# A change to a kernel

A Trainium2 kernel in raw Bass for eight cores. Each change is traced through the code before it is run; then its result is given, and at the end why.

## The inputs

From the reference program:

~~~python
kernel_name = 'mk_sandwich_d2_jaxref_1024_98ed29'
~~~

The reference program's inputs, by name, type and shape, before any split over the cores:

~~~text
L0_attn_x: float32 [16, 2048, 1024]
L0_attn_wq: float32 [1024, 256]
L0_attn_bq: float32 [256]
L0_attn_wqc: float32 [256, 896]
L0_attn_bqc: float32 [896]
L0_attn_wqr: float32 [1024, 128]
L0_attn_bqr: float32 [128]
L0_attn_wkv: float32 [1024, 256]
L0_attn_bkv: float32 [256]
L0_attn_wkr: float32 [1024, 128]
L0_attn_bkr: float32 [128]
L0_attn_wkc: float32 [256, 896]
L0_attn_bkc: float32 [896]
L0_attn_wv: float32 [256, 1024]
L0_attn_bv: float32 [1024]
L0_attn_wo: float32 [1024, 1024]
L0_attn_bo: float32 [1024]
L0_ffn_W_fc: float32 [4096, 1024]
L0_ffn_ln_w: float32 [4096]
L0_ffn_ln_b: float32 [4096]
L0_ffn_W_proj: float32 [1024, 4096]
L1_attn_w_qkv: float32 [1024, 3072]
L1_attn_w_out: float32 [1024, 1024]
L1_attn_b_out: float32 [1024]
L1_attn_mask_logits: float32 [33]
L1_ffn_q_node_w: float32 [15, 1024]
L1_ffn_q_node_b: float32 [15]
L1_ffn_q_w1: float32 [16, 1024, 64]
L1_ffn_q_b1: float32 [16, 64]
L1_ffn_q_w2: float32 [16, 64, 1024]
L1_ffn_q_b2: float32 [16, 1024]
L1_ffn_k_node_w: float32 [15, 1024]
L1_ffn_k_node_b: float32 [15]
L1_ffn_k_w1: float32 [16, 1024, 64]
L1_ffn_k_b1: float32 [16, 64]
L1_ffn_k_w2: float32 [16, 64, 1024]
L1_ffn_k_b2: float32 [16, 1024]
L1_ffn_v_node_w: float32 [15, 1024]
L1_ffn_v_node_b: float32 [15]
L1_ffn_v_w1: float32 [16, 1024, 64]
L1_ffn_v_b1: float32 [16, 64]
L1_ffn_v_w2: float32 [16, 64, 1024]
L1_ffn_v_b2: float32 [16, 1024]
~~~

## The kernel

This version passes the check below. Parts that the changes do not touch are left out, as marked.

~~~python
import math
import numpy as np
from contextlib import ExitStack
import concourse.bass as bass
import concourse.mybir as mybir
from concourse.bass_utils import run_bass_kernel_spmd
F32 = mybir.dt.float32
BF16 = mybir.dt.bfloat16
AF = mybir.ActivationFunctionType
ALU = mybir.AluOpType
AX = mybir.AxisListType
P = 128
S = 2048
D = 1024
NT = 16
NQB = 4
# ... lines 17 to 20 left out
NSCR = 6
# ... lines 22 to 24 left out
STG_KB, PT_KB, QZ_KB, POST_KB = 145, 153, 159, 179
TRI_KB, E16_KB, ONEROW_KB, MX_KB = 191, 191.25, 191.53125, 191.78125
EC_KB, SUM_KB, REC_KB, ROW_KB, G_KB, NW_KB = 192, 194, 196, 197, 199, 203
ONES_KB = 205.5
ARENA_KB = 206
class Queue:
# ... lines 31 to 34 left out
        self.items = []
        self.seen = {}
    def put(self, fn, after=(), signal=True, landing=None):
        most = {}
        for sem, val in flat(after):
            if val > most.get(sem.name, (sem, 0))[1]:
                most[sem.name] = (sem, val)
        waits = []
        for name, tok in most.items():
            if self.seen.get(name, 0) < tok[1]:
                self.seen[name] = tok[1]
                waits.append(tok)
        if landing is not None:
            self.items.append((fn, waits, (landing.sem, 16)))
            landing.count += 16
            return (landing.sem, landing.count)
        if signal:
            self.count += 1
            self.items.append((fn, waits, (self.sem, 1)))
            return (self.sem, self.count)
        self.items.append((fn, waits, None))
        return None
    def run(self, e):
        for fn, waits, inc in self.items:
            last = None
            if waits and self.attach and fn is not None:
                last = waits[-1]
# ... lines 62 to 67 left out
            if last is not None:
                ins.wait_op(last[0], last[1], "sem-ge")
# ... lines 70 to 85 left out
        self.idx = idx
        self.free = []
        self.ready = 0.0
class Side:
    def __init__(self):
        self.gens = []
    def add(self, gen):
        self.gens.append(gen)
    def step(self, n=1):
        for _ in range(n):
            for _ in range(len(self.gens)):
# ... lines 97 to 102 left out
                if waits is not True:
                    break
class Ctx:
    def __init__(self, nc, stack):
# ... lines 107 to 112 left out
        self.gp = Queue(sem("gp"), True)
        self.sp = Queue(sem("sp"), True)
        self.nland = 0
        self.arena = stack.enter_context(
            nc.sbuf_tensor("arena", [P, int(ARENA_KB * 512)], BF16))
        self.cols = stack.enter_context(nc.sbuf_tensor("cols", [P, 448], F32))
# ... lines 119 to 121 left out
        self.bank = [Bank(i) for i in range(8)]
        self.side = Side()
# ... lines 124 to 127 left out
    def landing(self):
        self.nland += 1
        return Landing(self.stack.enter_context(self.nc.semaphore(f"dma{self.nland}")))
    def bf(self, kb, n, p0=0, p1=P):
        o = int(round(kb * 512))
        return self.arena[p0:p1, o:o + n]
    def f32(self, kb, n, p0=0, p1=P):
        o = int(round(kb * 512))
        return self.arena[p0:p1, o:o + 2 * n].bitcast(F32)
    def col(self, n):
        o = self.ncol
        self.ncol += n
        assert self.ncol <= 448
        return self.cols[:, o:o + n]
# ... lines 142 to 145 left out
    def ps(self, b, n=1):
        return self.pall[:, b * 512:(b + n) * 512]
    def psbf(self, b):
        return self.pall[:, b * 512:(b + 1) * 512].bitcast(BF16)
    def mm(self, out, lhsT, rhs, start, stop, after=(), signal=False):
        return self.pe.put(lambda e: e.matmul(out, lhsT, rhs, start=start, stop=stop),
                           after, signal)
    def tr(self, out, in_, ident, after=(), signal=False):
        def f(e):
            with self.nc.allow_low_precision(reason="bf16 transpose"):
                return e.transpose(out, in_, ident)
        return self.pe.put(f, after, signal)
    def activ(self, out, in_, func, bias=0.0, scale=1.0, after=()):
        return self.act.put(
            lambda e: e.activation(out, in_, func, bias=bias, scale=scale), after)
    def tt(self, q, out, a, b, op, after=()):
        return q.put(lambda e: e.tensor_tensor(out, a, b, op), after)
# ... lines 163 to 168 left out
    def stt(self, q, out, a, s, b, op0, op1, after=()):
        return q.put(lambda e: e.scalar_tensor_tensor(out, a, s, b, op0, op1), after)
    def copy(self, q, out, in_, after=()):
        return q.put(lambda e: e.tensor_copy(out, in_), after)
    def red(self, out, in_, op, after=(), absval=None):
# ... lines 174 to 176 left out
    def memset(self, q, ap, v, after=()):
        return q.put(lambda e: e.memset(ap, v), after)
    def dmat(self, out, in_, landing, after=()):
        return self.sp.put(lambda e: e.dma_start_transpose(out, in_), after,
                           landing=landing)
    def dma(self, out, in_, landing, after=(), q=None):
        return (q or self.sp).put(lambda e: e.dma_start(out=out, in_=in_), after,
                                  landing=landing)
# ... lines 185 to 188 left out
    def idle(self):
        self.tick(0.3, 1, 0 if self.side.gens else 1)
# ... lines 191 to 193 left out
    def pause(self, us):
        until = self.now + us
        while self.now < until:
            yield True
# ... lines 198 to 223 left out
def v3(ap, a, b):
    return ap.rearrange("p (a b) -> p a b", a=a)
# ... lines 226 to 362 left out
def emit_consts(k):
    d = k.d
    k.tri = k.bf(TRI_KB, 128)
# ... lines 366 to 369 left out
    k.rec = k.bf(REC_KB, 512)
# ... lines 371 to 373 left out
    k.i16 = k.col(16)
    k.epsneg = k.col(1)
    k.half = k.col(1)
    z = k.memset(k.gp, k.onerow, 0.0)
    t = [k.memset(k.gp, k.ones, 1.0), k.memset(k.gp, k.epsneg, -0.5),
         k.memset(k.gp, k.half, 0.5), k.memset(k.gp, k.rec, 0.0),
         k.memset(k.gp, k.brow, 0.0),
         k.memset(k.gp, k.onerow[0:1, :], 1.0, [z])]
    k.t_ones = t[-1]
    k.bias = {}
    for n in ("l0_bq", "l0_bkv", "l0_bqc", "l0_bkc", "l0_bqr", "l0_bkr",
              "l1f_q_b1", "l1f_k_b1", "l1f_v_b1", "l0f_lnw"):
        k.bias[n] = k.col(INPUTS[n][1])
    k.nb = k.col(1)[0:80, :]
    k.cnegs = [[k.col(1) for _ in range(NT)] for _ in range(NSEQ)]
    k.scr = [dict(st=k.col(12), ag=k.col(2), ve=k.col(1), rs=k.col(1)) for _ in range(NSCR)]
    k.nscr = 0
    k.xr = [k.f32(POST_KB + 4 * i, 1024) for i in range(2)]
    k.xrl = [k.landing() for _ in range(2)]
    k.xst = [k.landing() for _ in range(2)]
    k.xrfree = [[], []]
    k.xnb = [k.bf(POST_KB + 8 + 2 * i, 1024) for i in range(2)]
    k.xnbfree = [[], []]
    k.xnbl = [k.landing() for _ in range(2)]
    k.ntile = 0
    k.ntilex = 0
    k.XT = v3(k.bf(XT_KB, 8 * S), 8, S)
    k.K = v3(k.bf(K_KB, 8 * S), 8, S)
    k.Q = v3(k.bf(Q_KB, 8 * S), 8, S)
    k.V = k.bf(V_KB, 16 * 1040)
    k.WO = v3(k.bf(WO_KB, 8 * 1024), 8, 1024)
    k.zt = [None] * NT
    k.xrbusy = [False, False]
# ... lines 407 to 415 stand in the diff
    k.t_tri = [k.dma(k.tri, d["c_tri"], k.landing(), q=k.gp),
               k.dma(k.e16, d["c_e16"], k.landing(), q=k.gp)]
    k.t_mx = k.dma(k.mx, d["c_mx"], k.landing(), q=k.gp)
def land(k, name):
    if name not in k.l:
        k.l[name] = k.landing()
    return k.l[name]
def tile_rows(t):
    return slice(t * P, (t + 1) * P)
def load_resid(k, src, t, after):
    i = k.ntile % 2
    k.ntile += 1
    while k.xrbusy[i]:
        yield True
    k.xrbusy[i] = True
    tok = k.dma(k.xr[i], src[tile_rows(t), :], k.xrl[i], [after, k.xrfree[i]])
    return i, tok
def emit_stats(k, halves, after, scale=None):
    s = k.scr[k.nscr % NSCR]
    k.nscr += 1
    a = k.dve.put(lambda e: e.bn_stats(s["st"][:, 0:6], halves[0]), after)
    b = k.dve.put(lambda e: e.bn_stats(s["st"][:, 6:12], halves[1]), ())
    c = k.dve.put(lambda e: e.bn_aggr(s["ag"], s["st"]), [a, b])
    if scale is None:
        e_ = k.ts(k.dve, s["ve"], s["ag"][:, 1:2], EPS, None, ALU.add, after=c)
    else:
        f = k.ts(k.dve, s["ve"], s["ag"][:, 1:2], scale, scale, ALU.mult, ALU.mult,
                 after=c)
        e_ = k.ts(k.dve, s["ve"], s["ve"], EPS, None, ALU.add, after=f)
    r = k.tt(k.gp, s["rs"], s["ve"], k.epsneg, ALU.pow, after=[e_, k.t_ones])
    return s, c, r
def emit_norm_tile(k, src, src_tok, t, xt_free, xout, lo=None):
    s, c, r = emit_stats(k, (src[:, 0:512], src[:, 512:1024]), src_tok)
    yield from k.pause(3.0)
# ... lines 450 to 452 left out
    a = k.ts(k.dve, xnb, src, s["ag"][:, 0:1], s["rs"], ALU.subtract, ALU.mult,
             after=[c, r, k.xnbfree[j]])
    done = [a]
    if lo is not None:
        done.append(lo["emit"](src, s, xnb, a))
    yield
    w = k.dmat(k.XT[:, :, tile_rows(t)], xnb, k.xnbl[j], [a, xt_free])
    k.xnbfree[j] = [w]
    if lo is not None:
        lo["tr"](t)
    xout[t] = w
    return done
def emit_post(k, ps, ps_tok, banks_give, t, xi, x_tok, seq, xt_free, xout, lo=None):
    s, c, r = emit_stats(k, (ps[:, 0:512], ps[:, 512:1024]), ps_tok)
    yield from k.pause(3.0)
    z = k.xr[xi]
    cn = k.cnegs[seq][t]
    a = k.stt(k.dve, z, ps, s["rs"], z, ALU.mult, ALU.add, after=[r, x_tok])
    banks_give(a)
    m = k.stt(k.dve, cn, s["ag"][:, 0:1], s["rs"], cn, ALU.mult, ALU.add, after=[c, r])
    st = k.dma(k.d["z"][seq][tile_rows(t), :], z, k.xst[xi], [a])
    k.zt[t] = st
    yield
    done = yield from emit_norm_tile(k, z, a, t, xt_free, xout, lo)
    k.xrfree[xi] = [st] + done
    k.xrbusy[xi] = False
# ... lines 479 to 485 stand in the diff
    sl = [[land(k, f"sum{i}{j}") for j in range(2)] for i in range(2)]
    steps = []
    for qb in range(NQB):
        for c in range(8):
            nk = 4 * qb + 4 if causal else 16
            for kt in range(nk):
                off = max(0, kt - 4 * qb) * 128 if causal else 0
                steps.append((qb, c, kt, off, kt == nk - 1))
    sbank = [(k.bank[0], k.bank[1]), (k.bank[2], k.bank[3])]
    k.ob = [k.bank[4], k.bank[5]]
    pt_free = k.zone.setdefault("pt", [[], [], []])
    stg_free = k.zone.setdefault("stg", [[], []])
    sum_toks = []
    state = {"npair": 0, "sum_toks": [], "evac": [], "late": None}
    k.zone.setdefault("sum", [])
    k.zone.setdefault("rec", [])
    k.zone["rec_used"] = False
    p_tok = {}
    def emit_s(i):
        qb, c, kt, off, last = steps[i]
        s = sbank[i % 2]
        n = 512 - off
        for h in range(2):
            lhs = k.K[64 * h:64 * h + 64, c, kt * 128:(kt + 1) * 128]
            rhs = k.Q[64 * h:64 * h + 64, c, qb * 512 + off:(qb + 1) * 512]
            out = k.ps(s[h].idx)[:, off:512]
            tok = k.mm(out, lhs, rhs, True, True,
                       [s[h].free, q_tok(qb), k_tok] if True else (), h == 1)
        k.last_qk = tok
        j = i % 3
        src = v3(k.ps(s[0].idx, 2), 2, 512)[:, :, off:512]
        dst = pt[j][:, :, off:512]
        e = k.activ(dst, src, AF.Exp, bias=bias_of(qb, c), scale=0.125,
# ... lines 519 to 529 stand in the diff
        vb = kt * 1040 + c * 130
        for h in range(2):
            ob = k.ob[h]
            tok = k.mm(k.ps(ob.idx)[:, off:512],
                       k.V[:, vb + 2 * h:vb + 2 * h + 128], pt[j][:, h, off:512],
                       kt == 0, last,
                       [p_tok[i], v_tok] + ([ob.free] if kt == 0 else []), h == 1)
        pt_free[j] = [tok]
        if not last:
# ... lines 539 to 545 stand in the diff
        swap_banks()
        qs = slice(qb * 512, (qb + 1) * 512)
        a = k.copy(k.gp, k.Q[0:64, c, qs], stg[par][0:64, 0:512], [w0])
        b = k.copy(k.dve, k.Q[64:128, c, qs], stg[par][64:128, 512:1024], [w1])
        s0 = k.dma(sums[2 * c:2 * c + 1, :], stg[par][64:65, 0:512], sl[par][0],
                   [w0, k.zone["sum"]])
        s1 = k.dma(sums[2 * c + 1:2 * c + 2, :], stg[par][63:64, 512:1024], sl[par][1],
                   [w1])
        stg_free[par] = [a, b, s0, s1]
# ... lines 555 to 561 stand in the diff
        ready = [b for b in k.xpool if b.ready <= k.now]
        if len(ready) < 2 or k.want:
            return
        for b in k.ob:
# ... lines 566 to 594 stand in the diff
        emit_recip()
    k.zone["vfree"] = [pt_free[j][0] for j in range(3)]
def emit_finish_qb(k, qb, r, evac, w_tok, load_src, load_after, seq, xt_free, xout,
# ... lines 598 to 604 stand in the diff
                   [r, b.free, k.t_ec, k.t_ones], True)
        yield
        o = k.tt(k.dve, k.Q[:, c, qs], k.Q[:, c, qs], k.ps(b.idx), ALU.mult,
                 [tok, evac])
        k.give([b], o, 1.6)
        oks.append(o)
    k.zone["rec"] = [tok]
    k.zone["rec_used"] = False
    yield from k.pause(1.0)
    live = []
    def tile_gen(t):
        xi, x_tok = yield from load_resid(k, load_src, t, load_after(t))
        banks = yield from k.take(2)
        ps = k.ps(banks[0].idx, 2)
        ts_ = tile_rows(t)
        n = 0
        for half in range(2):
            for c in range(9):
                hs = slice(half * 512, (half + 1) * 512)
                if c == 0:
                    tok = k.mm(ps[:, hs], k.onerow, k.brow[:, hs], True, False,
                               [b_.free for b_ in banks] + [w_tok, k.t_ones])
                else:
                    tok = k.mm(ps[:, hs], k.Q[:, c - 1, ts_], k.WO[:, c - 1, hs], False,
# ... lines 629 to 637 left out
    for t in range(4 * qb, 4 * qb + 4):
        while len(live) > 1:
            yield True
        live.append(t)
        k.side.add(tile_gen(t))
        yield
    while live:
        yield True
    if after_tiles is not None:
        yield from after_tiles(qb)
A_KB = [dict(wq=32, wkv=36, wqr=40, wkr=44, cos=145, sin=149, wqc=153, wv=175),
        dict(wq=165, wkv=169, wqr=145, wkr=149, cos=153, sin=157, wqc=161, wv=175)]
def a_state(k, wstart):
    k.astate = {"w": {}, "xin": [None] * NT, "wstart": wstart}
def emit_a_weights(k, seq):
    d = k.d
    st = k.astate
    def wload(name, kb, kc, n, after=()):
        v = v3(k.bf(kb, kc * n), kc, n)
        tok = k.dma(v, d[name].rearrange("(c p) m -> p c m", p=P), land(k, name),
                    [st["wstart"], after], q=k.gp)
# ... lines 659 to 668 stand in the diff
                      q=k.gp)
# ... lines 670 to 679 stand in the diff
    st = k.astate
    st["start"] = start
    x = d["x_in"][seq]
    for t in range(NT):
        k.t_cneg = k.memset(k.dve, k.cnegs[seq][t], 0.0)
    xs = [k.f32(97 + 4 * i, 1024) for i in range(4)]
    xb = [k.bf(52 + 2 * i, 1024) for i in range(4)]
    xl = [land(k, f"pre{i}") for i in range(4)]
# ... lines 688 to 701 stand in the diff
        src = xs[i]
        s, c, r = emit_stats(k, (src[:, 0:512], src[:, 512:1024]), x_tok[t])
        yield from k.pause(2.5)
        n = k.stt(k.dve, nmr[:, i:i + 1], s["ag"][:, 0:1], -1.0, s["rs"], ALU.mult,
                  ALU.mult, [c, r])
        a = k.activ(xb[i], src, AF.Identity, bias=nmr[:, i:i + 1], scale=s["rs"],
                    after=[n, bfree[i]])
        xfree[i] = [a]
# ... lines 710 to 717 stand in the diff
        while len(live) > 2:
            yield True
        live.append(t)
        k.side.add(tile(t))
        yield
def emit_block_a(k, seq, xout):
    d = k.d
    zone = k.zone
    if seq == 0:
        a_state(k, [])
        head = emit_a_start(k, 0, [])
        next(head)
# ... lines 730 to 736 stand in the diff
    start = [st_["start"], zone.get("end", [])]
    x = d["x_in"][seq]
    w = st_["w"]
    wload = st_["wload"]
    xin = st_["xin"]
    cosb, sinb = st_["cosb"], st_["sinb"]
    ct, st = st_["cos"], st_["sin"]
    wload("l0_wv", A_KB[seq]["wv"], 2, 1024, start)
# ... lines 745 to 751 stand in the diff
        for kc in range(nk):
            tok = k.mm(k.ps(b.idx), lhs(kc), rhs(kc), kc == 0, kc == nk - 1,
                       [after, b.free] if kc == 0 else (), kc == nk - 1)
        k.tick(1.76 if nk == 8 else 0.6, 2, 2)
# ... lines 756 to 766 stand in the diff
            for oc in range(2):
                b, tok = group(lambda kc: wv_[:, kc, oc * 128:(oc + 1) * 128],
                               lambda kc: k.XT[:, kc, cs], 8, [xts, wt])
                bs.append((b, tok))
# ... lines 771 to 773 left out
            a1 = k.stt(k.dve, t1, k.ps(bs[0][0].idx), k.bias[bname][:, 0:1],
                       cosb[:, cs], ALU.add, ALU.mult,
                       [bs[0][1], ct, rope_free[i], k.t_const, start])
            a2 = k.stt(k.dve, t2, k.ps(bs[1][0].idx), k.bias[bname][:, 1:2],
                       sinb[:, cs], ALU.add, ALU.mult, [bs[1][1], st])
            bs[0][0].free = [a1]
            bs[1][0].free = [a2]
            a3 = k.tt(k.dve, t1, t1, t2, ALU.add, [a1, a2])
# ... lines 782 to 788 stand in the diff
                b, tok = group(lambda kc: wv_[:, kc, oc * 128:(oc + 1) * 128],
                               lambda kc: k.XT[:, kc, cs], 8, [xts, wt])
                a = k.activ(dst[:, oc, cs], k.ps(b.idx), AF.Gelu,
                            bias=k.bias[bname][:, oc:oc + 1],
# ... lines 793 to 799 stand in the diff
    wload("l0_wkc", 145, 2, 896, [tr_done, pe_stage1])
    bvb = k.f32(149, 1024)
    bsrc = bass.AP(d["l0_bv"].tensor, d["l0_bv"].offset, [[0, P], [1, 1024]])
    t_bv = k.dma(bvb, bsrc, land(k, "bvb"), [tr_done, pe_stage1])
    state["ring"] = [k.bank[4], k.bank[5]]
    state["n"] = 0
    k.xpool = []
    bt = zone["vones"] = emit_vones(k, [start, tr_done, [tq[("l0_bkr", nq)] for nq in range(4)],
# ... lines 808 to 817 stand in the diff
                tok = k.mm(ps[:, hs], ckv[:, kc, tile_rows(t)], wvv[:, kc, hs], kc == 0,
                           kc == 1, [wvt, tq[("l0_bkv", t // 4)], s[half].free], kc == 1)
        out = dims(k.V[:, t * 1040:t * 1040 + 1], [[130, 8], [66, 2], [1, 64]])
        src = ps.rearrange("p (c h d) -> p c h d", c=8, h=2)
        a = k.tt(k.dve, out, src, bvb.rearrange("p (c h d) -> p c h d", c=8, h=2), ALU.add,
                 [tok, bt, start, t_bv])
        s[0].free = [a]
        s[1].free = [a]
        vtoks.append(a)
        k.tick(0.9, 1, 1)
        return tok
    sqb = [k.bf(POST_KB + 4 * i, S) for i in range(2)]
    sqfree = [k.xrfree[0] + k.xrfree[1], k.xrfree[0] + k.xrfree[1]]
    state["nsq"] = 0
    nmax = [k.named("a_q2", 4)[0:16, :],
            k.named("a_k2", 4)[0:16, :]]
    def norm_mms(c, dst, tok, first, last):
        i = state["nsq"] % 2
        state["nsq"] += 1
        sq = k.tt(k.dve, sqb[i], dst[:, c, :], dst[:, c, :], ALU.mult, [tok, sqfree[i]])
        def later():
            for nq in range(4):
                t_ = k.mm(k.ps(nq), k.e16[:, 14 - 2 * c:142 - 2 * c],
# ... lines 841 to 846 left out
    for idx, (wname, bname, src, dst, rb) in enumerate((
# ... lines 848 to 852 left out
        for c in range(7):
            for nq in range(NQB):
                cs = slice(nq * 512, (nq + 1) * 512)
                b, tok = group(lambda kc: wv_[:, kc, c * 128:(c + 1) * 128],
                               lambda kc: src[:, kc, cs], 2, [tq[(sb, nq)], wt])
                a = k.activ(dst[:, c, cs], k.ps(b.idx), AF.Gelu,
                            bias=k.bias[bname][:, c:c + 1],
                            after=[tok, start, pe_stage1, tr_done])
                b.free = [a]
                nc_ = 28 * idx + 4 * c + nq
                if nc_ >= 6 and nc_ % 5 == 0 and len(vtoks) < 11:
                    v_tile()
# ... lines 865 to 869 left out
        m = k.red(nmax[idx], v3(k.pall[0:16, 0:2048], 4, 512), ALU.max, [t_])
        for nq in range(4):
            k.bank[nq].free = [m]
    k2 = k.named("a_k2m", 1)[0:16, :]
    m1 = k.red(k2, nmax[1], ALU.max, [m])
    pr = k.named("a_pr", 64)
    pr16 = pr[0:16, :]
# ... lines 877 to 882 stand in the diff
    m4 = k.red(nb32, k.ps(0)[:, 0:64].rearrange("p (a b) -> p a b", b=2), ALU.max, [tok])
    k.bank[0].free = [m4]
    m5 = k.tt(k.gp, nb32, nb32, dims(k.half[:, 0:1], [[0, 32]]), ALU.pow, [m4])
    while len(vtoks) < NT:
        tok = v_tile()
        if len(vtoks) == NT - 1:
            m6 = k.ts(k.dve, nb32, nb32, -0.125, None, ALU.mult, after=[m5])
    a = vtoks[-1]
    wo_free = [tok, wdone]
    t_wo = k.dma(k.WO, d["l0_wo"].rearrange("(c p) m -> p c m", p=P), land(k, "l0_wo"),
                 [wo_free, a], q=k.gp)
    t_bo = k.dma(k.brow[0:1, :], d["l0_bo"], land(k, "brow"), [start, k.t_ones], q=k.gp)
# ... lines 895 to 897 left out
    k.xpool = [k.bank[6], k.bank[7]]
    for i in range(2):
        k.xrfree[i] = list(sqfree)
        k.xnbfree[i] = k.xnbfree[i] + list(sqfree)
    k.zone["pt"] = [[tok, wdone, tr_done] for _ in range(3)]
    k.zone["stg"] = [[tok, wdone, a, tr_done] for _ in range(2)]
    zone["v_done"] = [tok]
    def finish(qb, r, evac):
        while seq == 0 and qb == 3 and "qz_done" not in zone:
            yield True
        yield from emit_finish_qb(k, qb, r, evac, [t_wo, t_bo], x, lambda t: None,
# ... lines 909 to 915 stand in the diff
QCOL = {}
def quant_tile(k, m, i):
    if m == 0:
# ... lines 919 to 925 left out
    tok = k.dma(k.f32(QZ_KB + 4 * j, 1024), quant_tile(k, m, i), land(k, f"q{j}"), fr[j])
    return j, tok
def emit_quant_sum(k, m):
    acc = k.named(f"qacc{m}", 32)
    jobs = [quant_load(k, m, 0), quant_load(k, m, 1)]
    yield from k.pause(3.0)
    for i in range(32):
        j, tok = jobs.pop(0)
        a = k.red(acc[:, i:i + 1], k.f32(QZ_KB + 4 * j, 1024), ALU.add, [tok], absval=True)
# ... lines 935 to 937 left out
        yield from k.pause(SUM_US)
# ... lines 939 to 944 left out
    tok = k.mm(k.ps(b.idx)[:, 0:1], k.ones, acc[:, 0:1], True, True, [r, b.free, k.t_ones],
               True)
# ... lines 947 to 961 left out
def emit_quant_tiles(k):
    d = k.d
    zone = k.zone
# ... lines 965 to 986 left out
    state = {"over": False}
    zone["wfc_st"] = []
    zone["w2_st"] = []
    def sums():
# ... lines 991 to 1014 left out
        zone["uv_st"] = k.dma(d["uv"], uv, k.landing(), [uvt])
    k.bg.add(sums())
    n = 0
    for m in range(2):
        thr, tt_ = zone[f"thr{m}"]
        jobs = [quant_load(k, m, 0), quant_load(k, m, 1)]
        yield from k.pause(3.0)
        for i in range(32):
            o = n % nt
            n += 1
            while busy[o]:
# ... lines 1026 to 1028 left out
            halves = []
            for h in range(2):
                r = 2 * (n % 2) + h
                hs = slice(h * 512, (h + 1) * 512)
                a = k.ts(k.gp, t1[r], W[:, hs], thr[:, 1:2], None, ALU.is_lt,
                         after=[tok, tt_, t1free[r]])
                halves.append((r, hs, a))
            yield from k.pause(TERN_US)
            for r, hs, a in halves:
# ... lines 1038 to 1043 stand in the diff
            if m == 0:
                c, q = i // 4, i % 4
                wv = k.d["wfc"].rearrange("q p (c m) -> q p c m", c=8)
                otfree[o] = []
# ... lines 1048 to 1054 left out
    state["over"] = True
    while "uv_st" not in zone:
        yield True
    zone["qz_done"] = list(zone["qfree"]) + list(otfree) + [zone["uv_st"]]
def emit_prep_wqf(k):
    d = k.d
    zone = k.zone
    m = k.col(2)
    dead = [zone["wo"], zone["o"], zone["stg"], zone["pt"], zone["sum"]]
    tab = v3(k.f32(155, 512), 4, 128)
    lt = [k.dma(tab[0:33, 0, :], d["c_dftc"], k.landing(), dead),
# ... lines 1066 to 1072 stand in the diff
    a = k.dve.put(lambda e: e.reciprocal(m[0:33, 0:1], m[0:33, 0:1]), [a])
    a = k.tt(k.dve, m[0:33, 0:1], m[0:33, 0:1], m[0:33, 0:1], ALU.mult, [a])
    a = k.tt(k.dve, m[0:33, 0:1], m[0:33, 0:1], m[0:33, 1:2], ALU.mult, [a])
    b = k.ts(k.dve, tab[0:33, 2, :], tab[0:33, 0, :], m[0:33, 0:1], None, ALU.mult,
             after=[a, lt])
    c = k.ts(k.dve, tab[0:33, 3, :], tab[0:33, 1, :], m[0:33, 0:1], None, ALU.mult,
             after=[a])
    yield from k.pause(3.0)
# ... lines 1081 to 1083 left out
    tok = k.mm(k.ps(bk.idx)[:, 0:64], tab[0:33, 3, :], tab[0:33, 1, 0:64], False, True,
               (), True)
# ... lines 1086 to 1088 left out
    e0 = k.copy(k.dve, abd[0:64, 0:64], k.ps(bk.idx)[0:64, 0:64], [tok, z])
    e1 = k.copy(k.dve, abd[64:128, 64:128], k.ps(bk.idx)[64:128, 0:64], [tok, z])
    k.give([bk], e1, 1.5)
    yield from k.pause(1.5)
    out = k.bf(137, 1024)
    ofree = []
    wl = [land(k, "q0"), land(k, "q1")]
    Ws = [k.f32(129 + 4 * i, 1024) for i in range(2)]
    wfree = [dead, dead]
    def load(c):
# ... lines 1099 to 1104 stand in the diff
        for hh in range(2):
            (bk,) = yield from k.take()
            for q in range(4):
                dc_ = hh * 4 + q
                t_ = k.mm(k.ps(bk.idx)[:, q * 128:(q + 1) * 128],
                          W[:, dc_ * 128:(dc_ + 1) * 128], abd, True, True,
                          [toks[c], e0, e1, bk.free] if q == 0 else (), q == 3)
                yield
            e = k.copy(k.dve, out[:, hh * 512:(hh + 1) * 512], k.ps(bk.idx), [t_, ofree])
# ... lines 1114 to 1116 left out
        if c + 2 < 8:
            toks.append(load(c + 2))
# ... lines 1119 to 1123 left out
def emit_casts(k):
    k.cast = {}
    ls = [land(k, f"cast{c}") for c in range(8)]
    last = [[] for _ in ls]
# ... lines 1128 to 1134 left out
def emit_block_b(k, seq, xin, xout):
    d = k.d
    zone = k.zone
# ... lines 1138 to 1149 left out
    state = {}
# ... lines 1151 to 1171 left out
    for g in range(4):
        cs = slice(g * 512, (g + 1) * 512)
        while any(xin[t] is None for t in range(4 * g, 4 * g + 4)):
            k.idle()
        xts = [xin[t] for t in range(4 * g, 4 * g + 4)]
# ... lines 1177 to 1211 left out
        if g == 0:
            lo = k.f32(147, 1024)
            bc = []
            for nm, ap, row in (("u", ubc, 0), ("v", vbc, 1), ("l", lo, 2)):
                for h in range(2):
                    src = d["uv"][32 * h + row:32 * h + row + 1, :]
                    src = bass.AP(src.tensor, src.offset, [[0, P], [1, 512]])
                    bc.append(k.dma(ap[:, h * 512:(h + 1) * 512], src,
                                    land(k, f"bc{nm}{h}"),
                                    [zone["uv_st"], zone["wo"], zone["stg"],
                                     zone["pt"]]))
            vt = k.tt(k.dve, vbc, vbc, lo, ALU.add, bc)
            ty_free = [[vt], [vt]]
        bk = k.bank[3]
        while g > 0 and bk not in k.xpool:
# ... lines 1227 to 1234 left out
        m = k.ts(k.dve, mu4, k.ps(3)[:, 0:4], -1.0 / 4096.0, None, ALU.mult, after=[tok])
        v_ = k.ts(k.dve, v4, k.ps(3)[:, 4:8], 1.0 / 4096.0, EPS, ALU.mult, ALU.add)
        q_ = k.tt(k.dve, r4, mu4, mu4, ALU.mult, [m])
        v_ = k.tt(k.dve, v4, v4, r4, ALU.subtract, [v_, q_])
# ... lines 1239 to 1245 stand in the diff
            s = slots[tl % 2]
            ps = k.ps(s[0].idx, 2)
            xi, x_tok = k.main(load_resid(k, d["z"][seq], t, [k.zt[t]]))
            for hc in range(32):
                for half in range(2):
                    hs = slice(half * 512, (half + 1) * 512)
                    tok = k.mm(ps[:, hs], HG[:, hc, tl * 128:(tl + 1) * 128],
                               W2[:, hc, hs], hc == 0, hc == 31,
# ... lines 1254 to 1259 left out
            y1 = k.stt(k.dve, ty, ubc, mu4[:, tl:tl + 1], ps, ALU.mult, ALU.add,
# ... lines 1261 to 1263 left out
            y2 = k.stt(k.dve, ty, ty, r4[:, tl:tl + 1], vbc, ALU.mult, ALU.add, [y1, r_, vt])
            def post(t=t, ty=ty, y2=y2, xi=xi, x_tok=x_tok, xt_free=xt_free):
                def give(a_):
                    ty_free[t % 2] = [a_]
                yield from emit_post(k, ty, y2, give, t, xi, x_tok, seq, xt_free,
# ... lines 1269 to 1279 left out
def emit_block_c(k, seq, xin, xout):
    d = k.d
    zone = k.zone
# ... lines 1283 to 1296 left out
    ring = [k.bank[i] for i in (4, 5, 6, 7)]
# ... lines 1298 to 1304 left out
    for nq in range(NQB):
        cs = slice(nq * 512, (nq + 1) * 512)
        while any(xin[t] is None for t in range(4 * nq, 4 * nq + 4)):
            k.idle()
        xts = [xin[t] for t in range(4 * nq, 4 * nq + 4)]
# ... lines 1310 to 1340 left out
    k_tok = a
# ... lines 1342 to 1347 left out
    qtok = {}
# ... lines 1349 to 1353 left out
    state = {"n": 0}
    def emit_q(qb):
        cs = slice(qb * 512, (qb + 1) * 512)
        xts = [xin[t] for t in range(4 * qb, 4 * qb + 4)]
# ... lines 1358 to 1366 left out
        toks = []
# ... lines 1368 to 1413 left out
        qtok[qb] = toks
# ... lines 1415 to 1423 left out
    for t in range(NT):
        s = slots[t % 3]
        ps = k.ps(s[0].idx, 2)
        for half in range(2):
            hs = slice(half * 512, (half + 1) * 512)
# ... lines 1429 to 1440 left out
    t_wo = k.dma(k.WO, wide("l1_wo"), land(k, "c_wo"), wv_done, q=k.gp)
    if seq == 0:
        k.bg.add(emit_casts(k))
    k.xpool = [k.bank[6], k.bank[7]]
    k.bank[6].free = list(k.bank[6].free)
    xn32 = k.f32(QZ_KB + 6, 1024)
    lob = k.bf(QZ_KB + 10, 1024)
    XLT = v3(k.bf(QZ_KB + 12, 4096), 8, 512)
    G = k.bf(G_KB, S, 0, 80)
    fr = {"xn32": [wk_done], "lob": [wk_done], "xlt": [wk_done]}
    lot = {}
    def lo_emit(src, s, xnb, a):
        f = k.ts(k.dve, xn32, src, s["ag"][:, 0:1], s["rs"], ALU.subtract, ALU.mult,
                 after=[fr["xn32"]])
        g = k.tt(k.dve, lob, xn32, xnb, ALU.subtract, [f, a, fr["lob"]])
# ... lines 1456 to 1458 left out
    def lo_tr(t):
        w = k.dmat(XLT[:, :, (t % 4) * 128:(t % 4 + 1) * 128], lob, land(k, "lot"),
                   [lot["tok"], fr["xlt"]])
        fr["lob"] = [w]
# ... lines 1463 to 1468 stand in the diff
            [lot[t] for t in range(4 * qb, 4 * qb + 4)]
        n = 0
        for wgt, src in ((nwh, None), (nwl, None), (nwh, XLT)):
            for dc in range(8):
                rhs = k.XT[:, dc, cs] if src is None else XLT[:, dc, :]
                tok = k.mm(ps, wgt[:, dc, :], rhs, n == 0, n == 23,
# ... lines 1475 to 1481 left out
        g = k.ts(k.dve, G[:, cs], ps, k.nb, 0.0, ALU.add, ALU.is_ge, after=[tok])
# ... lines 1483 to 1485 left out
    lo = {"emit": lo_emit, "tr": lo_tr}
    zone["g_tok"] = [None] * NQB
    zone["sel"] = [None] * NQB
    def finish(qb, r, evac):
        return emit_finish_qb(k, qb, r, evac, [t_wo, t_bo], d["z"][seq],
# ... lines 1491 to 1495 left out
        while qb not in qtok:
            k.idle()
        return qtok[qb]
    def btokens(qb):
        while qb not in btok:
            k.idle()
        return btok[qb]
    k.side.add(emit_q(1))
    def q_then_finish(qb, r, evac):
        if qb + 2 < NQB:
# ... lines 1506 to 1508 left out
        yield from finish(qb, r, evac)
# ... lines 1510 to 1518 left out
                k.give([b], zone["sel"][g], 1.4)
        if qb == 1:
            zone["vw1"] = k.dma(k.Q[:, :, 0:1024], d["h_l1f_v_w1"], land(k, "d_v1"),
# ... lines 1522 to 1528 stand in the diff
    d = k.d
    zone = k.zone
    W = {}
    def wload(f, i, a1, after):
        t1 = k.dma(a1, d[f"h_l1f_{f}_w{i}"], land(k, f"d_{f}{i}"),
                   [k.cast[f"l1f_{f}_w{i}"], after])
        W[(f, i)] = (a1, t1)
    W[("v", 1)] = (k.Q[:, :, 0:1024], zone["vw1"])
    late = [zone["vfree"], zone["stg"], zone["pt"], zone["sum"], zone["q_done"]]
    wload("v", 2, v3(k.bf(48, 8192), 8, 1024), [k.last_qk])
# ... lines 1539 to 1541 left out
    def b2load(f, kb, after):
        ap = k.bf(kb, 1024, 0, MXC)
        b2[f] = (ap, k.dma(ap, d[f"l1f_{f}_b2"], land(k, f"b2{f}"), after, q=k.gp))
    b2load("v", SUM_KB, late)
    G = k.bf(G_KB, S, 0, 80)
    HM = [v3(k.bf(STG_KB + 8 * i, 4096), 8, 512) for i in range(2)]
    hm_free = [[late], [zone["vfree"], zone["pt"], zone["q_done"]]]
    SEL = [k.bf(kb, 512, 0, MXC) for kb in SEL_KB]
# ... lines 1550 to 1556 left out
    acc_free = []
    accb_free = []
# ... lines 1559 to 1570 left out
    st = {"nh": 0, "no": 0, "ns": 1, "nsq": 0, "alt": 0}
# ... lines 1572 to 1592 left out
    def hidden(f, g):
# ... lines 1594 to 1596 left out
        cs = slice(g * 512, (g + 1) * 512)
        while gt[g] is None or any(xin[t] is None for t in range(4 * g, 4 * g + 4)):
            k.idle()
        xts = [xin[t] for t in range(4 * g, 4 * g + 4)]
# ... lines 1601 to 1612 left out
        toks = [sel[g]]
# ... lines 1614 to 1645 left out
    def out_fm(f, g, hd, dst, after, mx_dst, then):
        i, toks, _ = hd
        H = HM[i]
        cs = slice(g * 512, (g + 1) * 512)
# ... lines 1650 to 1652 left out
        for ds in range(8):
# ... lines 1654 to 1692 left out
    def out_v(g, hd):
        i, toks, _ = hd
# ... lines 1695 to 1698 left out
        for tl in range(4):
# ... lines 1700 to 1703 left out
            for half in range(2):
                hs = slice(half * 512, (half + 1) * 512)
# ... lines 1706 to 1734 left out
    for n in range(12):
# ... lines 1736 to 1754 left out
        elif f == "q":
            qtok = out_fm("q", g, hd, k.XT, [hd[2]], q2[:, g:g + 1],
# ... lines 1757 to 1769 left out
    rec = [k.named("b_mu", 4), k.named("b_r", 4)]
    def scores(qb):
        i = qb % 2
        cs = slice(qb * 512, (qb + 1) * 512)
        acc = None
        toks = []
        for kt in range(16):
            b = sring[sstate["n"] % 4]
            sstate["n"] += 1
            for dc in range(8):
                tok = k.mm(k.ps(b.idx), k.K[:, dc, kt * 128:(kt + 1) * 128],
                           k.XT[:, dc, cs], dc == 0, dc == 7,
                           [outtok["k"], outtok["q"], b.free] if dc == 0 else (), dc == 7)
            e = k.activ(Pm[i][:, kt, :], k.ps(b.idx), AF.Exp, bias=nb4[:, qb:qb + 1],
                        scale=1.0 / 32.0, after=[tok, btok[qb], pfree[i]])
            b.free = [e]
            toks.append(e)
            if kt == 0:
                acc = k.copy(k.dve, PS[i], Pm[i][:, kt, :], [e, psfree[i]])
            else:
                acc = k.tt(k.dve, PS[i], PS[i], Pm[i][:, kt, :], ALU.add, [e, acc])
            k.tick(2.1, 1)
            if norms:
                norms.pop(0)()
        ptok[qb] = (toks, acc)
        return tok
    def values(qb):
        i = qb % 2
        toks, acc = ptok[qb]
# ... lines 1799 to 1806 left out
        b.free = [r]
        for tl in range(4):
# ... lines 1809 to 1811 left out
            xi, x_tok = k.main(load_resid(k, d["z"][seq], t, [k.zt[t]]))
            for kt in range(16):
                for half in range(2):
                    hs = slice(half * 512, (half + 1) * 512)
# ... lines 1816 to 1821 left out
            def post(t=t, ps=ps, s=s, tok=tok, xi=xi, x_tok=x_tok, rc=rec[i][:, tl:tl + 1],
# ... lines 1823 to 1825 left out
                yield from k.pause(3.0)
                z = k.xr[xi]
                cn = k.cnegs[seq][t]
                a1 = k.tt(k.dve, sc["rs"], sc["rs"], rc, ALU.mult, [rr])
                a2 = k.stt(k.dve, z, ps, sc["rs"], z, ALU.mult, ALU.add, [a1, x_tok])
                s[0].free = [a2]
                s[1].free = [a2]
                a3 = k.stt(k.dve, sc["ve"], sc["ag"][:, 0:1], sc["rs"], cn, ALU.mult,
                           ALU.add, [a1, c])
                a4 = k.ts(k.dve, z, z, sc["ve"], None, ALU.subtract, after=[a2, a3])
                o = k.dma(d["y_out"][seq][tile_rows(t), :], z, k.xst[xi], [a4])
# ... lines 1837 to 1841 left out
            g = post()
            next(g)
            k.side.add(g)
        pfree[i] = [tok]
        return tok
    if seq + 1 < NSEQ:
        a_state(k, [qtok, acc_free])
        for _ in emit_a_weights(k, seq + 1):
            pass
    scores(0)
    scores(1)
# ... lines 1853 to 1861 stand in the diff
        k.idle()
    zone["end"] = [end, zone["d_last"]]
def emit_all(k):
    emit_consts(k)
    for seq in range(NSEQ):
        xb, xc, xd = [None] * NT, [None] * NT, [None] * NT
        emit_block_a(k, seq, xb)
        emit_block_b(k, seq, xb, xc)
        emit_block_c(k, seq, xc, xd)
        emit_block_d(k, seq, xd)
    for q in (k.sp, k.gp):
        q.put(None, k.outs)
def build_program():
    nc = bass.Bass("TRN2", target_bir_lowering=False)
    with ExitStack() as stack:
# ... lines 1877 to 1880 left out
        block.gpsimd(lambda e: k.gp.run(e))
# ... lines 1882 to 1898 left out
~~~

## The check

Each version is built for the chip and then run in the instruction-level simulator with its race detector on. The run must end, and the outputs must be finite and agree with the reference within bounds. A version can fail by a data race, a semaphore race, a deadlock, NaN or inf, wrong values, a read of memory that it has not written, or a refusal by the build. The simulator fills memory that was never written with NaN and refuses most reads of bytes that still belong to an earlier tile. The race detector takes semaphore waits and drains, with what follows from them, as order. Queue order serves between TensorE's matmuls and transposes, except in the row-tile case below; on another engine it does not order a compute instruction's write after an earlier compute instruction's read, whatever the distance. It also counts as data races, when nothing orders them, two engines on one PSUM bank and 32-partition quadrant, reads included; two matmuls from different row tiles of one tiling mode into one bank and quadrant; and two Pool instructions in which different Q7 cores both read or both write the same 16 partitions, the cores being counted from each operand's start partition. A wait on an engine's compute instruction covers its earlier compute instructions. Most reads of SBUF or PSUM bytes last written under another tensor's name are refused, padding included.

## Change 1, to the kernel above

~~~diff
--- before.py
+++ after.py
@@ -407,9 +407,11 @@
     k.l = {}
     k.zone = {}
     k.want = False
+def emit_biases(k):
+    d = k.d
+    k.t_const = [k.dma(ap, d[n], k.landing()) for n, ap in k.bias.items()]
 def emit_late_consts(k):
     d = k.d
-    k.t_const = [k.dma(ap, d[n], k.landing()) for n, ap in k.bias.items()]
     k.t_const.append(k.dma(k.nb, d["l1f_nb"], k.landing()))
     k.t_i16 = k.dma(k.i16[0:16, :], d["c_ident"][0:16, 0:16], k.landing())
     k.t_ec = k.dma(k.ec, d["c_ec"], k.landing(), q=k.gp)
@@ -479,7 +481,8 @@
 def emit_vones(k, after):
     v = dims(k.V[:, 64:65], [[130, 128], [1, 2]])
     return k.memset(k.gp, v, 1.0, after)
-def emit_attention(k, tag, causal, bias_of, bias_tok, q_tok, k_tok, v_tok, finish, rate):
+def emit_attention(k, tag, causal, bias_of, bias_tok, q_tok, k_tok, v_tok, finish, rate,
+                   act_copy=False):
     pt = [v3(k.bf(PT_KB + 2 * i, 1024), 2, 512) for i in range(3)]
     stg = [k.f32(STG_KB + 4 * i, 1024) for i in range(2)]
     sums = k.f32(SUM_KB, 512, 0, 16)
@@ -519,11 +522,15 @@
                     after=[tok, bias_tok(qb), pt_free[j]])
         s[0].free = [e]
         s[1].free = [e]
+        p_tok[i] = e
+        if qb == 0:
+            emit_mask(i)
+    def emit_mask(i):
+        qb, c, kt, off, last = steps[i]
         if causal and kt >= 4 * qb:
-            dd = pt[j][:, :, off:off + 128]
+            dd = pt[i % 3][:, :, off:off + 128]
             tri = dims(k.tri, [[0, 2], [1, 128]])
-            e = k.tt(k.dve, dd, dd, tri, ALU.mult, [e, k.t_tri])
-        p_tok[i] = e
+            p_tok[i] = k.tt(k.dve, dd, dd, tri, ALU.mult, [p_tok[i], k.t_tri])
     def emit_pv(i):
         qb, c, kt, off, last = steps[i]
         j = i % 3
@@ -539,7 +546,11 @@
             return
         par = state["npair"] % 2
         state["npair"] += 1
-        w0 = k.copy(k.dve, stg[par][:, 0:512], k.ps(k.ob[0].idx), [tok, stg_free[par]])
+        if act_copy:
+            w0 = k.activ(stg[par][:, 0:512], k.ps(k.ob[0].idx), AF.Identity,
+                         after=[tok, stg_free[par]])
+        else:
+            w0 = k.copy(k.dve, stg[par][:, 0:512], k.ps(k.ob[0].idx), [tok, stg_free[par]])
         w1 = k.copy(k.dve, stg[par][:, 512:1024], k.ps(k.ob[1].idx), [tok, stg_free[par]])
         k.ob[0].free = [w0]
         k.ob[1].free = [w1]
@@ -555,7 +566,7 @@
         state["sum_toks"] += [s0, s1]
         state["evac"] += [a, b]
         if c == 7:
-            state["late"] = [3, qb, state["sum_toks"], state["evac"]]
+            state["late"] = [3, qb, state["sum_toks"], state["evac"], 0]
             state["sum_toks"] = []
             state["evac"] = []
     def swap_banks():
@@ -566,29 +577,36 @@
             b.ready = k.now + 2.0
         k.xpool, k.ob = k.ob, ready
     def emit_recip():
-        n, qb, toks, evac = state["late"]
+        n, qb, toks, evac, part = state["late"]
         if n > 0:
             state["late"][0] -= 1
             return
-        state["late"] = None
-        while k.zone["rec_used"]:
-            k.idle()
-        k.zone["rec_used"] = True
-        rec = k.rec[0:16, :]
+        if part == 0:
+            while k.zone["rec_used"]:
+                k.idle()
+            k.zone["rec_used"] = True
+        cols = slice(part * 128, (part + 1) * 128)
         def frec(e):
             with k.nc.allow_low_precision(reason="recip"):
-                return e.reciprocal(rec, sums)
+                return e.reciprocal(k.rec[0:16, cols], sums[:, cols])
         r = k.dve.put(frec, [toks, k.zone["rec"]])
+        if part < 3:
+            state["late"][4] += 1
+            return
+        state["late"] = None
         k.zone["sum"] = [r]
         k.side.add(finish(qb, r, evac))
     for i in range(len(steps)):
         emit_s(i)
+        if i >= 1 and steps[i - 1][0]:
+            emit_mask(i - 1)
         if i >= 2:
             emit_pv(i - 2)
         if state["late"]:
             emit_recip()
-        rs, rb = rate(steps[i][0], i)
+        rs, rb = rate(steps[i][0], i, causal and steps[i][2] >= 4 * steps[i][0])
         k.tick(0.55 + 0.55 * (512 - steps[i][3]) / 512, rs, rb)
+    emit_mask(len(steps) - 1)
     emit_pv(len(steps) - 2)
     emit_pv(len(steps) - 1)
     while state["late"]:
@@ -598,7 +616,7 @@
                    lo=None, after_tiles=None):
     qs = slice(qb * 512, (qb + 1) * 512)
     oks = []
-    yield from k.pause(2.0)
+    yield from k.pause(7.0 if qb == NQB - 1 else 2.0)
     for c in range(8):
         (b,) = yield from k.take()
         tok = k.mm(k.ps(b.idx), k.ec[:, c * 128:(c + 1) * 128], k.rec, True, True,
@@ -659,10 +677,13 @@
         st["w"][name] = (v, tok)
     st["wload"] = wload
     at = A_KB[seq]
+    if seq == 0:
+        k.identb = k.bf(113, 128)
+        k.t_identb = k.dma(k.identb, d["c_ident"], k.landing(), q=k.gp)
+        wload("l0_wq", at["wq"], 8, 256)
+        yield
+        wload("l0_wkv", at["wkv"], 8, 256)
     wload("l0_wqr", at["wqr"], 8, 256)
-    yield
-    if seq == 0:
-        st["wstart"] = [st["x3"]]
     st["cosb"] = k.bf(at["cos"], S)
     st["sinb"] = k.bf(at["sin"], S)
     st["cos"] = k.dma(st["cosb"], d["c_cos"], land(k, "cos"), st["wstart"],
@@ -670,10 +691,11 @@
     st["sin"] = k.dma(st["sinb"], d["c_sin"], land(k, "sin"), st["wstart"],
                       q=k.gp)
     wload("l0_wkr", at["wkr"], 8, 256)
-    wload("l0_wq", at["wq"], 8, 256)
-    wload("l0_wkv", at["wkv"], 8, 256)
     if seq == 0:
         emit_late_consts(k)
+    else:
+        wload("l0_wq", at["wq"], 8, 256)
+        wload("l0_wkv", at["wkv"], 8, 256)
     wload("l0_wqc", at["wqc"], 2, 896)
 def emit_a_start(k, seq, start):
     d = k.d
@@ -688,14 +710,13 @@
     bl = [land(k, f"preb{i}") for i in range(4)]
     nmr = k.named("a_nmr", 4)
     xfree = [[st["wstart"]] for _ in range(4)]
-    bfree = [[start] for _ in range(4)]
+    bfree = [[st["wstart"]] for _ in range(4)]
     x_tok = {}
     def load(t):
         i = t % 4
         x_tok[t] = k.dma(xs[i], x[tile_rows(t), :], xl[i], xfree[i])
     for t in range(4):
         load(t)
-    st["x3"] = x_tok[3]
     live = []
     def tile(t):
         i = t % 4
@@ -710,8 +731,22 @@
         if t + 4 < NT:
             load(t + 4)
         yield
-        w = k.dmat(k.XT[:, :, tile_rows(t)], xb[i], bl[i], [a, start])
-        bfree[i] = [w]
+        while not start and seq:
+            yield True
+        if seq == 0:
+            yield from k.pause(1.5)
+            b = k.bank[6 + t % 2]
+            for dc in range(8):
+                ds = slice(dc * 128, (dc + 1) * 128)
+                tok = k.tr(k.psbf(b.idx)[:, ds], xb[i][:, ds], k.identb,
+                           [a, k.t_identb, b.free] if dc == 0 else (), dc == 7)
+            w = k.activ(k.XT[:, :, tile_rows(t)], v3(k.psbf(b.idx), 8, 128), AF.Identity,
+                        after=[tok])
+            b.free = [w]
+            bfree[i] = [tok]
+        else:
+            w = k.dmat(k.XT[:, :, tile_rows(t)], xb[i], bl[i], [a, start])
+            bfree[i] = [w]
         st["xin"][t] = w
         live.remove(t)
     for t in range(NT):
@@ -730,7 +765,8 @@
         k.side.add(head)
         first = emit_a_weights(k, 0)
         next(first)
-        while k.astate["xin"][2] is None:
+        emit_biases(k)
+        while k.astate["xin"][3] is None:
             k.idle()
         next(first, None)
     st_ = k.astate
@@ -745,7 +781,7 @@
     k.xpool = []
     cq = v3(k.bf(129, 2 * S), 2, S)
     ckv = v3(k.bf(137, 2 * S), 2, S)
-    state = {"n": 0, "ring": list(k.bank)}
+    state = {"n": 0, "ring": k.bank[0:6] if seq == 0 else list(k.bank)}
     def group(lhs, rhs, nk, after):
         b = state["ring"][state["n"] % len(state["ring"])]
         state["n"] += 1
@@ -756,11 +792,7 @@
         return b, tok
     tq = {}
     rope_free = [[], []]
-    for nq in range(NQB):
-        while any(xin[t] is None for t in range(4 * nq, 4 * nq + 4)):
-            k.idle()
-        cs = slice(nq * 512, (nq + 1) * 512)
-        xts = [xin[t] for t in range(4 * nq, 4 * nq + 4)]
+    def rotary(nq, cs, xts):
         for name, bname, dst in (("l0_wqr", "l0_bqr", k.Q), ("l0_wkr", "l0_bkr", k.K)):
             wv_, wt = w[name]
             bs = []
@@ -782,7 +814,9 @@
             a = k.activ(dst[:, 7, cs], t1, AF.Gelu, after=[a3, start])
             rope_free[i] = [a]
             tq[(bname, nq)] = a
-            tr_done = a3
+            state["tr"] = a3
+        return tok
+    def content(nq, cs, xts):
         for name, bname, dst in (("l0_wq", "l0_bq", cq), ("l0_wkv", "l0_bkv", ckv)):
             wv_, wt = w[name]
             for oc in range(2):
@@ -793,7 +827,15 @@
                             after=[tok, k.t_const, start])
                 b.free = [a]
                 tq[(bname, nq)] = a
-                pe_stage1 = tok
+        return tok
+    for nq in range(NQB):
+        while any(xin[t] is None for t in range(4 * nq, 4 * nq + 4)):
+            k.idle()
+        cs = slice(nq * 512, (nq + 1) * 512)
+        xts = [xin[t] for t in range(4 * nq, 4 * nq + 4)]
+        for part in ((content, rotary) if seq == 0 else (rotary, content)):
+            pe_stage1 = part(nq, cs, xts)
+        tr_done = state["tr"]
         if seq == 0 and nq == 1:
             k.bg.add(emit_quant_all(k))
     k.drain()
@@ -808,10 +850,11 @@
                                         [tq[("l0_bqr", nq)] for nq in range(4)]])
     wvv, wvt = w["l0_wv"]
     vtoks = []
+    vslots = [(k.bank[6], k.bank[7])]
     def v_tile():
         t = len(vtoks)
-        s = (k.bank[6], k.bank[7])
-        ps = k.ps(6, 2)
+        s = vslots[t % len(vslots)]
+        ps = k.ps(s[0].idx, 2)
         for half in range(2):
             hs = slice(half * 512, (half + 1) * 512)
             for kc in range(2):
@@ -877,6 +920,9 @@
     m2 = k.ts(k.dve, nmax[0], nmax[0], k2, None, ALU.mult, after=[m1])
     m3 = k.tt(k.dve, v3(pr16, 4, 16), dims(nmax[0], [[1, 4], [0, 16]]),
               dims(k.i16[0:16, :], [[0, 4], [1, 16]]), ALU.mult, [m2, k.t_i16])
+    vslots.append((k.bank[4], k.bank[5]))
+    while len(vtoks) < NT - 3:
+        v_tile()
     tok = k.mm(k.ps(0)[:, 0:64], k.ones[0:16, :], pr16, True, True,
                [m3, k.t_ones, k.bank[0].free], True)
     nb32 = k.named("a_nb", 32)
@@ -909,7 +955,7 @@
                                   seq, [pe_stage1, zone.get("qz_done", [])], xout)
     emit_attention(k, "a", True, lambda qb, c: nb32[:, qb * 8 + c:qb * 8 + c + 1],
                    lambda qb: m6, lambda qb: qk[0], qk[1], a, finish,
-                   lambda qb, i: (1, 2))
+                   lambda qb, i, diag: (1, 1 if diag and qb else 3), act_copy=seq == 0)
     if seq == 0:
         while "qz_done" not in zone:
             k.tick(0.5, 1, 2)
@@ -1038,6 +1084,8 @@
                 b = k.stt(k.dve, ot[o][:, hs.start // 512, :], W[:, hs], thr[:, 0:1], t1[r], ALU.is_gt,
                           ALU.subtract, [tok, a, tt_, otfree[o]])
                 t1free[r] = [b]
+                if hs.start == 0:
+                    yield
             zone["qfree"][j] = [b]
             if i + 2 < 32:
                 jobs.append(quant_load(k, m, i + 2))
@@ -1066,7 +1114,7 @@
           k.dma(tab[0:33, 1, :], d["c_dfts"], k.landing(), dead),
           k.dma(m[0:33, 0:1], d["l1_mask"], k.landing()),
           k.dma(m[0:33, 1:2], d["c_dftk"], k.landing())]
-    yield
+    yield from k.pause(20.0)
     a = k.activ(m[0:33, 0:1], m[0:33, 0:1], AF.Exp, scale=-1.0, after=lt)
     yield
     a = k.ts(k.dve, m[0:33, 0:1], m[0:33, 0:1], 1.0, None, ALU.add, after=[a])
@@ -1099,6 +1147,7 @@
         return k.dma(Ws[c % 2], d["l1_wqT"][c * 128:(c + 1) * 128, :], wl[c % 2],
                      wfree[c % 2])
     toks = [load(0), load(1)]
+    yield from k.pause(12.0)
     for c in range(8):
         W = Ws[c % 2]
         ev = []
@@ -1239,7 +1288,7 @@
         r_ = k.tt(k.gp, r4, v4, dims(k.epsneg, [[0, 4]]), ALU.pow, [v_])
         bk.free = [m, v_]
         k.xpool = [bk]
-        if seq == 0 and g == 0:
+        if seq == 0 and g == 1:
             k.bg.add(emit_prep_wqf(k))
         for tl in range(4):
             t = 4 * g + tl
@@ -1463,6 +1512,7 @@
         lot[t] = w
     def route(qb):
         cs = slice(qb * 512, (qb + 1) * 512)
+        yield from k.pause(9.0)
         (b,) = yield from k.take()
         ps = k.ps(b.idx)[0:80, :]
         need = [xout[t] for t in range(4 * qb, 4 * qb + 4)] + \
@@ -1522,7 +1572,7 @@
                                 [zone["o"], k.cast["l1f_v_w1"]])
     emit_attention(k, "c", False,
                    lambda qb, c: nbias[qb % 2][:, c:c + 1], btokens, qtokens, k_tok, [a],
-                   q_then_finish, lambda qb, i: (2 if qb and i % 4 == 0 else 1, 1))
+                   q_then_finish, lambda qb, i, diag: (2 if qb and i % 4 == 0 else 1, 1))
     while k.bg.gens:
         k.tick(0.3, 0, 1)
 def emit_block_d(k, seq, xin):
@@ -1853,9 +1903,10 @@
     values(0)
     scores(2)
     values(1)
-    send = scores(3)
+    xstart = []
     if seq + 1 < NSEQ:
-        k.side.add(emit_a_start(k, seq + 1, [send]))
+        k.side.add(emit_a_start(k, seq + 1, xstart))
+    xstart.append(scores(3))
     values(2)
     end = values(3)
     while any(k.xrbusy):
~~~

### Trace

1. Hunks in order.
- `emit_biases` is split out of `emit_late_consts`.
- `emit_attention` gains `act_copy`; the causal mask moves to `emit_mask`, on `pt[i % 3]`.
- `w0` may run on ScalarE, from `k.ob[0]` into `stg`.
- `emit_recip` works in four 128-column parts.
- `emit_finish_qb` pauses longer.
- `emit_a_weights` adds `k.identb` at 113 KB and reorders loads.
- `emit_a_start` changes `bfree` from `start` to `st["wstart"]`; seq 0 transposes on TensorE through banks 6 and 7.
- `emit_block_a` uses ring 0..5 for seq 0, the `content`/`rotary` functions, and V slots (6,7) and (4,5).
- Quant, prep and route get yields or pauses.
- `emit_block_d` adds the next sequence's `emit_a_start` before `scores(3)`, with `xstart` empty until that returns.

2. Biases. `emit_biases(k)` assigns `k.t_const` before `next(first, None)` reaches `emit_late_consts`, which appends. The first readers are emitted after both. It closes.

3. Mask. For qb 0, `emit_mask(i)` follows the exp at once. For later qb, trip i runs `emit_mask(i - 1)` before `emit_pv(i - 2)`, and the last step gets its own call. Is a PV emitted with an unmasked token? At i = 10, mask 9 and PV 8 are issued, and mask 8 was issued at trip 9. `pt[i % 3]` is not reused by exp i+3 until `pt_free` from PV i. It closes.

4. `w0` on ScalarE waits for `tok` and `stg_free[par]`, while `w1` reads the other bank on VectorE. The banks differ, so the PSUM collision rule is not touched.

5. Reciprocal parts. With the countdown at 3, the calls at offsets 0, 1, 2 only decrement; parts 0..3 fall at offsets 3..6. The next pair's sums are DMAed at offset 8 or later (qb 1 has `nk` = 8), so `zone["sum"] = [r]` exists by then, and r is the last VectorE part. `finish` gets that r. It closes.

6. Identity. `k.i16` is F32 and is filled from `c_ident` on the SP queue, so `c_ident` is evidently F32; the bf16 copy is a cast. The Trainium skill's DMA page allows a cast only on the GpSimd path, and the line has `q=k.gp`. The slice `[0:16, 0:16]` suggests a larger tensor; its declaration is left out. `xs` ends at 97 + 16 = 113 KB, so 113..113.25 KB does not meet it. The later Gelu writes into Q wait for `tr_done`, which follows matmuls issued after every transpose. It closes.

7. Transposes for seq 0. Eight 128-column bf16 outputs make 1024 x 2 = 2048 bytes, one bank. The first transpose waits for `a`, `k.t_identb` and `b.free`; the eighth signals. The copy to XT waits for `tok`, `b.free = [w]` holds the next user, and `bfree[i] = [tok]` holds the next `xb` write. The ring excludes banks 6 and 7, and `v_tile` later waits for their `free`. It closes.

8. Stage order. Seq 0 ends with rotary and seq 1 with content; `pe_stage1` takes the token of whichever is last, and `tr_done` is the last `a3`. Content writes into K wait for both. The added V slot uses banks 4 and 5 with their own `free` lists. It closes.

9. Seq 1 start. Is `xb` still guarded? Before, `bfree = [[start] ...]` with `start = [send]`, the last matmul of `scores(3)`. Now it is `st["wstart"]`, which `a_state(k, [qtok, acc_free])` sets: the end of the q projection and an accumulator release, neither of which covers a score matmul. The new `while not start and seq: yield True` stands after `a = k.activ(xb[i], src, ...)` and the next load, so within a tile it holds only the DMA transpose into XT.

10. What lies at `xb`? It is 52 + 2i KB, so 52..60 KB for both sequences. The base constants are left out, but the code fixes the owner. `wload("v", 2, v3(k.bf(48, 8192), ...), [k.last_qk])` puts weights at 48..64 KB once the last QK matmul is done. That region cannot be Q: `vw1` sits in `k.Q[:, :, 0:1024]` at the same time, and Q also holds attention outputs. It cannot be XT, which `hidden` still reads, nor V, whose release is `vfree`. It is K. Seq 0 agrees: weights at 32..48 and `xb` at 52..60 lie beside K chunk 7, written by rotary. Chunks of 2048 bf16 are 4 KB, so `xb` covers K chunks 5 and 6.

11. Is K live? `scores(3)` runs for kt = 0..15, and each trip reads `k.K[:, dc, kt * 128:(kt + 1) * 128]` for dc = 0..7, chunks 5 and 6 included. The side generator is added just before it, and every trip calls `k.tick(2.1, 1)`, which steps side work. The 16 trips cover about 33 us. A tile needs its load, stats and a 2.5 us pause before the activation is emitted, so it falls among early or middle trips, other side work notwithstanding.

12. Does another wait close it? Suppose tile 0's activation is emitted after exp kt = 5. ScalarE has then waited for the matmuls up to kt = 5, so K columns 0..767 are finished reading. The write is 1024 bf16 per `xb[i]`: i = 0 covers columns 0..1023 of chunk 5, i = 1 columns 1024..2047, and i = 2 and 3 the same of chunk 6. Matmuls kt = 6..15 still read columns 768..2047. The activation's other tokens, `n` and its VectorE chain, come from x loads and stats, not from later score matmuls. Those matmuls wait for `outtok` and `b.free` (exps), which gives tile 1 or tile 2 no order after the later reads. ScalarE writes and TensorE reads of the same bytes are unordered.

13. The XT transpose keeps `start`, and x loads at 97..113 KB had `wstart` before, so those are unchanged. Added pauses and the route delay move only emission times.

14. Forecast: the `xb` activations for the second sequence write K bytes that `scores(3)` still reads, with the former `send` wait gone. Side-scheduling lines are partly left out, so the exact trip is unknown, but the window is wide. The race detector should report this before any wrong output is compared.

Verdict before the run: it fails with a data race (chance of passing: 6 in 100).

### Result

The version failed with a data race.

~~~text
RaceCondition: Single-core race (core 0)
WRITE(arena) without proper synchronization with prior op READ(arena) which is PE instruction #10107, but this WRITE is only synchronized with PE instructions through #10101.
Prior Instruction I-16879 :  PE Matmult out=[dt.float32@pall_set+1536:[[4096, 128], [1, 512]]] in=[dt.bfloat16@arena_set+11776:[[105472, 128], [1, 512]], dt.bfloat16@arena_set+27264:[[105472, 128], [1, 128]]] start_tensor_calc=False stop_tensor_calc=False tile_size=(128, 128) tile_position=(0, 0) 
Current Instruction I-3320 : ACT Activation wait:S[dve]>=1989 out=[dt.bfloat16@arena_set+26624:[[105472, 128], [1, 1024]]] in=[dt.float32@arena_set+24832:[[52736, 128], [1, 1024]], dt.float32@cols_set+225:[[448, 128], [1, 1]], dt.float32@cols_set+144:[[448, 128], [1, 1]], 0] func=ActivationFunctionType.Identity  update:S[act]++1
~~~

## Trying a fix

Steps 9 to 12 found this. The ScalarE write at arena+26624 is `xb[0]`, at 52 KB; PE #10107 reads arena+27264, chunk 5 at kt = 5, while order ends at #10101. The activation must wait for the token of `scores(3)`, hence be emitted after it exists.

~~~diff
--- before.py
+++ after.py
@@ -711,5 +711,5 @@
     nmr = k.named("a_nmr", 4)
     xfree = [[st["wstart"]] for _ in range(4)]
-    bfree = [[st["wstart"]] for _ in range(4)]
+    bfree = [[start] for _ in range(4)]
     x_tok = {}
     def load(t):
@@ -726,4 +726,6 @@
         n = k.stt(k.dve, nmr[:, i:i + 1], s["ag"][:, 0:1], -1.0, s["rs"], ALU.mult,
                   ALU.mult, [c, r])
+        while not start and seq:
+            yield True
         a = k.activ(xb[i], src, AF.Identity, bias=nmr[:, i:i + 1], scale=s["rs"],
                     after=[n, bfree[i]])
@@ -732,6 +734,4 @@
             load(t + 4)
         yield
-        while not start and seq:
-            yield True
         if seq == 0:
             yield from k.pause(1.5)
~~~

`bfree` holds the same list object as `xstart`, so an activation emitted after the append waits for the last score matmul. Early loads and stats remain. At most three tiles hold a scratch set of six while `scores(3)` is emitted, and they resume in `values(2)`. The retained `s["rs"]` is the new risk, since side-scheduling lines are left out. Faults later in the second sequence may also have been hidden. Chance of passing: 84 in 100.

The patched version passed the check.

The run confirms that, in the simulator, holding the activation until `scores(3)` has returned cures the fault; the patched version was not run on a chip. The hunks were not tested singly. By the code, the gate alone makes the order: ScalarE's exp for kt = 15 already waits for the last score matmul, so for an activation emitted after it `Queue.put` drops the repeated wait that the `bfree` line asks for. The early ScalarE normalisation is given up, while the first loads and statistics stay early. That the tiles "resume in `values(2)`" rests partly on left-out lines. Moving `xb` off K would be the other place to mend; no free space is shown.

## Why change 1 failed

The deciding rule comes from the Trainium skill's overview: engines order only through semaphores, so a write needs a wait that covers the last reader of its bytes on another engine. Before the change the activation asked for `start = [send]`, and the generator was created after `scores(3)`, so the activation also stood on the ScalarE queue behind the exp that waits for that token.

A chip could read overwritten K and give wrong scores (not run).

The trace in hindsight. The forecast was right, by the right cause. Steps 9 to 12 decided it: the lost `send` wait, K as owner of 52..60 KB, and live reads in `scores(3)`.

Step 3 is false: "At i = 10, mask 9 and PV 8 are issued, and mask 8 was issued at trip 9". In the causal call qb 0 has 8 × 4 = 32 steps, so at i = 10 `emit_s` issues mask 10 itself, and mask 8 came at trip 8. The delayed mask starts with qb 1; its closure still holds.

Step 10 inferred K's base without its constant; the addresses fit 32 KB. Step 12's kt = 5 was a supposition; the run shows order through kt 4 for tile 0. Step 6's F32 `c_ident` was inferred from the `k.i16` load on the SP queue, its declaration being left out. The patched version showed no second fault.

To carry over. When a change starts a prefetch earlier and swaps its buffer's release token, find whose bytes the buffer overlays and check that the new token, or a gate placed before the first write, covers their last reader.
